# A change to a kernel

A Trainium2 kernel in raw Bass. Each change is traced through the code before it is run; then its result is given, and at the end why.

## The inputs

From the reference program:

~~~python
kernel_name = 'mk_adj_preln_d4_adj_r2_1e66c8'
~~~

The reference program's inputs, by name, type and shape:

~~~text
x: float32 [128, 64, 256]
adj: bool [128, 64, 64]
L0_gnn_Wq: float32 [256, 256]
L0_gnn_bq: float32 [256]
L0_gnn_Wk: float32 [256, 256]
L0_gnn_bk: float32 [256]
L0_gnn_Wv: float32 [256, 256]
L0_gnn_bv: float32 [256]
L0_gnn_Wo: float32 [256, 256]
L0_gnn_bo: float32 [256]
L1_gnn_Wq: float32 [256, 256]
L1_gnn_Wk: float32 [256, 256]
L1_gnn_Wv: float32 [256, 256]
L1_gnn_Wo: float32 [256, 256]
L1_gnn_bo: float32 [256]
L2_gnn_W: float32 [4, 256, 256]
L2_gnn_bW: float32 [4, 256]
L2_gnn_attn: float32 [4, 256, 256]
L2_gnn_A_w: float32 [256, 1024]
L2_gnn_fc_w: float32 [256, 256]
L2_gnn_g1_w: float32 [256, 256]
L2_gnn_g2_w: float32 [256, 256]
L2_gnn_gbias: float32 [256]
L3_gnn_map_w: float32 [256, 256]
L3_gnn_map_b: float32 [256]
L3_gnn_q_w: float32 [256, 256]
L3_gnn_q_b: float32 [256]
L3_gnn_k_w: float32 [256, 256]
L3_gnn_k_b: float32 [256]
L3_gnn_gcn_map_w: float32 [256, 256]
L3_gnn_gcn_map_b: float32 [256]
L3_gnn_gcn_W: float32 [32, 32]
~~~

## The kernel

This version passes the check below. Parts that the changes do not touch are left out, as marked.

~~~python
from contextlib import ExitStack
import numpy as np
import concourse.bass as bass
from concourse import mybir
ALU = mybir.AluOpType
ACT = mybir.ActivationFunctionType
AX = mybir.AxisListType
F32 = mybir.dt.float32
F32R = mybir.dt.float32r
BF16 = mybir.dt.bfloat16
U8 = mybir.dt.uint8
P = 128
S = 64
D = 256
KC = D // P
PAIRS = 2
TOK = PAIRS * P
NB = TOK // S
# ... lines 19 to 24 left out
        self.sem, self.per_group, self.base = sem, per_group, 0
    def layer_done(self, groups):
        self.base += groups * self.per_group
class Group:
    def __init__(self, reg, c):
        self.reg, self.c, self.slot = reg, c, c % 2
    def back(self, k):
        return Group(self.reg, self.c - k)
    def times(self, n):
        return self.c * n if self.reg is None else self.reg * (2 * n) + self.c * n
    def exists(self, groups):
        return self.reg is not None or 0 <= self.c < groups
def after(eng, signal, g, k=None, apart=None):
# ... lines 38 to 48 left out
def after_dma(eng, signals, g, apart=None):
# ... lines 50 to 68 left out
class Core:
    def __init__(self, nc, ctx, groups):
        self.nc, self.ctx, self.groups = nc, ctx, groups
# ... lines 72 to 74 left out
        self.ps = ctx.enter_context(nc.psum_tensor("banks", [P, 8, BANK], F32))
# ... lines 76 to 85 left out
    def once(self, name):
        if name not in self.counters:
            self.counters[name] = Once(self.ctx.enter_context(self.nc.semaphore(name)))
        return self.counters[name]
    def wait_constants(self, eng):
        eng.wait_ge(self.constants_ready.sem, 1)
# ... lines 92 to 100 left out
        self.sem = sem
# ... lines 102 to 108 left out
class LayerNorm:
    def __init__(self, core, ctx, tag, x_dram, want_f32=False):
# ... lines 111 to 116 stand in the diff
        self.var_eps = sb("var_eps", [P, 2, PAIRS])
        self.rstd = sb("rstd", [P, 2, PAIRS])
# ... lines 119 to 131 left out
        self.hT_in_psum = s("hT_in_psum")
        self.hT_hi_ready = s("hT_hi_ready")
# ... lines 134 to 143 stand in the diff
            return
        after_dma(dve, self.x_loaded, g)
        for p in range(PAIRS):
            last = nc.vector.bn_stats(self.stats[:, u, p, :], self.x[:, u, p, :])
        last.then_inc(self.stats_ready.sem, 1)
    def variance(self, dve, g):
        nc, u = self.nc, g.slot
        after(dve, self.stats_ready, g, apart=self.core)
# ... lines 152 to 154 left out
        after(dve, self.mean_var_ready, g)
        after(dve, self.rstd_ready, g.back(2))
# ... lines 157 to 167 stand in the diff
        self.nc.vector.scalar_tensor_tensor(
# ... lines 169 to 174 stand in the diff
        after(act, self.hT_in_psum, g.back(2))
        for p in range(PAIRS):
            last = self.nc.scalar.activation(self.h[:, u, p, :], self.x[:, u, p, :], ACT.Relu,
# ... lines 178 to 183 stand in the diff
                last = self.nc.tensor.transpose(self.core.ps[:, bank, c * TOK + p * P:c * TOK + (p + 1) * P],
# ... lines 185 to 190 stand in the diff
        if self.want_f32:
# ... lines 192 to 197 stand in the diff
                                     self.hT_hi[:, u], ALU.subtract).then_inc(self.hT_lo_ready.sem, 1)
def rows(w):
    return w.rearrange("(c p) n -> p c n", p=P)
def everywhere(b):
    return b.partition_broadcast(P)
def attention_layer(core, tag, x_dram, y_dram, adj, weights, biases, heads, static_mask):
    nc, ps, groups = core.nc, core.ps, core.groups
    HD = D // heads
    HPC = P // HD
    HH = heads // 2
    TP = BANK // (heads * S)
    NT = PAIRS // TP
    VW = HD + 1
    SCALE = float(HD) ** -0.5
    wq, wk, wv, wo = weights
    bq, bk, bv, bo = biases
    ctx = ExitStack()
    with ctx:
        sb = lambda n, shape, dt=F32: ctx.enter_context(nc.sbuf_tensor(f"{tag}_{n}", shape, dt))
        ln = LayerNorm(core, ctx, tag, x_dram)
        w_stage = sb("w_stage", [P, 4, KC, D])
        w_hi = sb("w_hi", [P, 4, KC, D], F32R)
        w_lo = sb("w_lo", [P, 4, KC, D], F32R)
        b_col = sb("b_col", [P, 3, KC])
# ... lines 222 to 241 left out
        allowed_ready = s("allowed_ready")
# ... lines 243 to 267 left out
        B_HT = B_OT = 0
        B_Q, B_K, B_V, B_PROJ = 1, 2, 1, 3
        B_S, B_O = 4, 6
        B_PT = [4, 5] if NT == 2 else [5]
        w_loaded = core.once("setup_loaded_" + tag)
        hi_split = core.once("setup_hi_" + tag)
        lo_split = core.once("setup_lo_" + tag)
        made = core.once("setup_made_" + tag)
        MADE = 4
        n_loads = 4 + (3 if bq is not None else 0) + 1
# ... lines 278 to 283 stand in the diff
                for n, b in enumerate((bq, bk, bv)):
                    sp.dma_start(b_col[:, n], b).then_inc(w_loaded.sem, 16)
            sp.dma_start(bo_row[:], everywhere(bo)).then_inc(w_loaded.sem, 16)
            def step(g):
                if g.exists(groups):
                    ln.load(sp, g)
                    after(sp, mask_ready, g.back(2), apart=core)
                    sp.dma_start(adj_u8[:, g.slot], adj[bass.ds(g.times(TOK), TOK), :]
                                 .rearrange("(p q) t -> q p t", q=P)).then_inc(adj_loaded[g.slot].sem, 16)
                r = g.back(2)
                if r.exists(groups):
                    after(sp, x_bo_ready, r.back(2), apart=core)
                    sp.dma_start(x_res[:, r.slot], tokens_of(x_dram, r)).then_inc(x_res_loaded[r.slot].sem, 16)
                e = g.back(3)
                if e.exists(groups):
                    after(sp, y_ready, e, apart=core)
                    sp.dma_start(tokens_of(y_dram, e), y[:, e.slot]).then_inc(y_stored[e.slot].sem, 16)
            run_steps(sp, step, groups, 3)
            for e in (groups - 2, groups - 1):
                after_dma(sp, y_stored, Group(None, e))
# ... lines 304 to 315 stand in the diff
                    after_dma(pool, adj_loaded, g)
                    after(pool, scores_in_psum, g.back(2), apart=core)
                    if static_mask is None:
                        nc.gpsimd.tensor_scalar(mask[:, g.slot], adj_u8[:, g.slot], -1.0, MASKED,
                                                ALU.add, ALU.mult).then_inc(mask_ready.sem, 1)
                    else:
                        nc.gpsimd.tensor_scalar(allowed[:, g.slot], adj_u8[:, g.slot], -1.0, MASKED,
                                                ALU.add, ALU.mult).then_inc(allowed_ready.sem, 1)
                        after(pool, allowed_ready, g)
                        nc.gpsimd.tensor_tensor(mask[:, g.slot], allowed[:, g.slot],
                                                core.not_eye64[:].unsqueeze(1).to_broadcast([P, PAIRS, S]),
                                                ALU.mult).then_inc(mask_ready.sem, 1)
                r = g.back(2)
                if r.exists(groups):
                    after_dma(pool, x_res_loaded, r)
                    after(pool, y_ready, r.back(2))
                    nc.gpsimd.tensor_tensor(x_bo[:, r.slot], x_res[:, r.slot],
                                            bo_row[:].unsqueeze(1).to_broadcast([P, PAIRS, D]),
                                            ALU.add).then_inc(x_bo_ready.sem, 1)
# ... lines 335 to 340 stand in the diff
            core.wait_constants(act)
            act.wait_ge(made.sem, MADE)
            def step(g):
# ... lines 344 to 356 left out
                if c2.exists(groups):
                    for t in range(NT):
                        after(act, shifted_ready, c2, t + 1)
                        after(act, probT_in_psum, c2.back(2), t + 1)
                        nc.scalar.activation(prob[:, c2.slot, t], shifted[:, c2.slot, t], ACT.Exp,
                                             scale=SCALE).then_inc(prob_ready.sem, 1)
# ... lines 363 to 374 left out
                if b1.exists(groups):
                    after(act, k_in_psum, b1)
                    for hp in range(HPC // 2):
                        r0 = hp * HD
                        for c in range(KC):
                            src = ps[r0:r0 + HD, B_K, c * TOK:(c + 1) * TOK].rearrange("p (b t) -> p b t", b=NB)
                            dst = k_bd[r0:r0 + HD, b1.slot, c, :, hp, :]
                            if bk is not None:
                                last = nc.scalar.activation(dst, src, ACT.Identity, bias=b_col[r0:r0 + HD, 1, c:c + 1],
                                                            scale=1.0)
# ... lines 385 to 389 left out
                if c2.exists(groups):
                    for t in range(NT):
                        after(act, probT_in_psum, c2, t + 1)
                        after(act, o_in_psum, c2.back(2))
                        nc.scalar.activation(probT[:, c2.slot, t], ps[:, B_PT[t], :].rearrange("p (j k) -> p j k", k=P),
                                             ACT.Copy).then_inc(probT_ready.sem, 1)
                if b1.exists(groups):
                    after(act, v_in_psum, b1)
                    after(act, o_in_psum, b1.back(2))
                    for par in range(2):
                        src = ps[0:S, B_V, :].rearrange("q (p j a e) -> q p j a e", p=PAIRS, j=HH, a=2)[:, :, :, par, :]
                        last = nc.scalar.activation(v_bd[par * S:(par + 1) * S, b1.slot, :, 0, :, par, 0:HD], src, ACT.Copy)
                    last.then_inc(v_act_ready.sem, 1)
                if g.exists(groups):
                    after(act, v_in_psum, g.back(2))
                    ln.evacuate_hi(act, g, B_HT)
# ... lines 406 to 411 stand in the diff
                nc.vector.tensor_tensor(w_lo[:, n], w_stage[:, n], w_hi[:, n],
                                        ALU.subtract).then_inc(lo_split.sem, 1)
            core.wait_constants(dve)
            dve.wait_ge(made.sem, MADE)
            def step(g):
                c2, b1, e = g.back(2), g.back(1), g.back(3)
                def softmax_shift(t):
                    bank = ps[:, B_S + t, :].rearrange("p (h t) -> p h t", t=S)
                    after(dve, scores_in_psum, c2, t + 1)
                    nc.vector.reduce_max(smax[:, c2.slot, t], bank, AX.X).then_inc(smax_ready.sem, 1)
# ... lines 422 to 452 left out
                if b1.exists(groups):
                    after(dve, k_in_psum, b1)
                    after(dve, scores_in_psum, b1.back(2))
                    for hp in range(HPC // 2, HPC):
                        r0 = hp * HD
                        src = ps[r0:r0 + HD, B_K, :].rearrange("p (c b t) -> p c b t", c=KC, b=NB)
# ... lines 459 to 467 left out
                    for par in range(2):
                        src = ps[S:P, B_V, :].rearrange("q (p j a e) -> q p j a e", p=PAIRS, j=HH, a=2)[:, :, :, par, :]
# ... lines 470 to 474 left out
                if c2.exists(groups):
                    bank = ps[:, B_O:B_O + PAIRS, 0:heads * VW].rearrange("q p (h e) -> q p h e", h=heads)
                    after(dve, o_in_psum, c2)
                    nc.vector.reciprocal(rz[:, c2.slot], bank[:, :, :, HD]).then_inc(rz_ready.sem, 1)
                    after(dve, rz_ready, c2)
                    after(dve, oT_in_psum, c2.back(2))
                    for p in range(PAIRS):
                        last = nc.vector.tensor_tensor(
                            o[:, c2.slot, p].rearrange("q (h e) -> q h e", h=heads), bank[:, p, :, 0:HD],
                            rz[:, c2.slot, p].unsqueeze(2).to_broadcast([P, heads, HD]), ALU.mult)
                    last.then_inc(o_ready.sem, 1)
                if NT == 2 and g.exists(groups):
                    after(dve, v_in_psum, g.back(2))
                    ln.evacuate_lo(dve, g, B_HT)
# ... lines 489 to 494 stand in the diff
            ident_bf = core.ident_bf
            def weight(n):
                return (w_hi[:, n], w_lo[:, n])
            def project_T(n, src_hi, src_lo, bank):
                for oc in range(KC):
# ... lines 500 to 511 left out
            def step(g):
                c2, b1, e = g.back(2), g.back(1), g.back(3)
                if c2.exists(groups):
                    u = c2.slot
                    for t in range(NT):
# ... lines 517 to 538 left out
                        for pl in range(TP):
                            for b in range(2):
                                pb = (t * TP + pl) * 2 + b
                                for c in range(KC):
                                    col = pl * heads * S + c * HPC * S
# ... lines 544 to 611 left out
    sq = np.arange(S)
# ... lines 613 to 623 left out
    same = np.kron(np.eye(2, dtype=np.float32), np.ones((S, S), np.float32))
# ... lines 625 to 631 left out
    core.ident_bf = ctx.enter_context(nc.sbuf_tensor("ident_bf", [P, P], BF16))
    core.static_mask = ctx.enter_context(nc.sbuf_tensor("static_mask", [P, ns], BF16))
    core.minus_half = ctx.enter_context(nc.sbuf_tensor("minus_half", [P, 16], F32))
    core.ident = c[:, 0:P]
    core.eye64 = c[:, P:P + S]
    core.not_eye64 = c[:, P + S:2 * P]
    core.same_batch = c[:, 2 * P:3 * P]
    loaded = core.once("constants_loaded")
    core.waits_passed = core.once("waits_passed")
    core.constants_ready = core.once("constants_ready")
    with nc.Block() as block:
        @block.sync
        def _(sp):
            sp.dma_start(c[:], const).then_inc(loaded.sem, 16)
        @block.vector
        def _(dve):
            dve.wait_ge(loaded.sem, 16)
            nc.vector.memset(core.minus_half[:], -0.5)
            nc.vector.tensor_copy(core.ident_bf[:], c[:, 0:P])
            nc.vector.tensor_copy(core.static_mask[:], c[:, 3 * P:n]).then_inc(core.constants_ready.sem, 1)
def gated_graph_layer(core, x_dram, y_dram, adj, w, b):
    nc, ps, groups = core.nc, core.ps, core.groups
    heads, HD = 8, D // 8
    HPC, HH = P // HD, heads // 2
    VW = HD + 1
    NT = PAIRS
    SCALE = float(HD) ** -0.5
    THRESHOLD = 0.1
    ctx = ExitStack()
    with ctx:
        sb = lambda n, shape, dt=F32: ctx.enter_context(nc.sbuf_tensor(f"l3_{n}", shape, dt))
        ln = LayerNorm(core, ctx, "l3", x_dram)
        w_stage = sb("w_stage", [P, 5, KC, D])
        block_w = sb("block_w", [P, P])
        w_hi = sb("w_hi", [P, 4, KC, D], F32R)
        w_lo = sb("w_lo", [P, 4, KC, D], F32R)
        b_col = sb("b_col", [P, 4, KC])
        qk_bias = sb("qk_bias", [P, 2, KC])
        m_bias = sb("m_bias", [P, D])
        sem_bias = sb("sem_bias", [P, D])
# ... lines 672 to 721 left out
        used = ln.used + ["x_res_loaded", "adj_loaded", "y_stored", "mask_ready", "keep_ready", "q_in_psum", "k_in_psum",
                          "v_in_psum", "m_in_psum", "q_ready", "m_ready", "m_sq_ready", "norm_sq_ready", "norm_cl_ready",
                          "r_norm_ready", "n_ready", "nT_in_psum", "nT_ready", "n_bd_ready", "k_bd_act_ready",
                          "v_dve_ready", "scores_in_psum_of_2", "smax_ready_of_2", "shifted_ready_of_2",
# ... lines 726 to 731 stand in the diff
        hi_split = core.once("setup_hi_l3")
        preset = core.once("setup_preset_l3")
        made = core.once("setup_made_l3")
        PRESET, MADE = 5, 6
        W_MAP, W_QT, W_KT, W_MAPT, W_GMAP = range(5)
# ... lines 737 to 742 stand in the diff
                sp.dma_start(b_col[:, i], b[name]).then_inc(w_loaded.sem, 16)
            sp.dma_start(m_bias[:], everywhere(b["map_row"])).then_inc(w_loaded.sem, 16)
            sp.wait_ge(zeroed.sem, 1)
            for i in range(HPC):
                sp.dma_start(block_w[i * HD:(i + 1) * HD, i * HD:(i + 1) * HD], w["gcn_WT"]).then_inc(w_loaded.sem, 16)
            def step(g):
                if g.exists(groups):
                    ln.load(sp, g)
                    after(sp, mask_ready, g.back(2), apart=core)
                    after(sp, keep_ready, g.back(2), apart=core)
                    sp.dma_start(adj_u8[:, g.slot], adj[bass.ds(g.times(TOK), TOK), :]
                                 .rearrange("(p q) t -> q p t", q=P)).then_inc(adj_loaded[g.slot].sem, 16)
                r = g.back(2)
                if r.exists(groups):
                    after(sp, y_ready, r.back(2), apart=core)
                    sp.dma_start(x_res[:, r.slot], tokens_of(x_dram, r)).then_inc(x_res_loaded[r.slot].sem, 16)
                e = g.back(3)
                if e.exists(groups):
                    after(sp, y_ready, e, apart=core)
                    sp.dma_start(tokens_of(y_dram, e), y[:, e.slot]).then_inc(y_stored[e.slot].sem, 16)
            run_steps(sp, step, groups, 3)
            for e in (groups - 2, groups - 1):
                after_dma(sp, y_stored, Group(None, e))
# ... lines 766 to 771 stand in the diff
            pool.wait_ge(preset.sem, 3)
            nc.gpsimd.memset(v_bd[0:S, :, :, :, :, 0, HD:VW], 1.0).then_inc(preset.sem, 1)
            nc.gpsimd.memset(v_bd[S:P, :, :, :, :, 1, HD:VW], 1.0).then_inc(preset.sem, 1)
            core.wait_constants(pool)
            def step(g):
                if g.exists(groups):
                    ln.root(pool, g)
                b1 = g.back(1)
                if b1.exists(groups):
                    u = b1.slot
                    after(pool, norm_cl_ready, b1)
                    after(pool, n_ready, b1.back(2))
                    nc.gpsimd.tensor_tensor(r_norm[:, u], norm_cl[:, u], core.minus_half[:, 0:PAIRS * heads],
                                            ALU.pow).then_inc(r_norm_ready.sem, 1)
                    after(pool, r_norm_ready, b1)
                    after(pool, nT_in_psum, b1.back(2))
                    nc.gpsimd.tensor_tensor(n[:, u], m[:, u], r_norm[:, u].unsqueeze(2).to_broadcast([P, PAIRS * heads, HD]),
                                            ALU.mult).then_inc(n_ready.sem, 1)
# ... lines 790 to 797 stand in the diff
            core.wait_constants(act)
            act.wait_ge(preset.sem, PRESET)
            act.wait_ge(made.sem, MADE)
            def step(g):
                c2, b1 = g.back(2), g.back(1)
                def exponentials(i):
# ... lines 804 to 806 left out
                    nc.scalar.activation(prob[:, c2.slot, i], shifted[:, c2.slot, i], ACT.Exp,
                                         scale=SCALE).then_inc(prob_ready.sem, 1)
# ... lines 809 to 851 left out
                if g.exists(groups):
                    after(act, sem_in_psum, g.back(2))
                    ln.evacuate_hi(act, g, B_HT)
                if c2.exists(groups):
                    evacuate_linkedT(1)
# ... lines 857 to 872 stand in the diff
            def step(g):
                c2, b1, e = g.back(2), g.back(1), g.back(3)
                def softmax_shift(i):
                    u = c2.slot
                    bank = ps[:, B_S + i, :].rearrange("p (h t) -> p h t", t=S)
                    after(dve, scores_in_psum, c2, i + 1)
                    nc.vector.reduce_max(smax[:, u, i], bank, AX.X).then_inc(smax_ready.sem, 1)
                    after(dve, smax_ready, c2, i + 1)
                    after(dve, prob_ready, c2.back(2), i + 1)
                    nc.vector.tensor_tensor(shifted[:, u, i], bank,
                                            smax[:, u, i].unsqueeze(2).to_broadcast([P, heads, S]),
                                            ALU.subtract).then_inc(shifted_ready.sem, 1)
# ... lines 885 to 896 left out
                if e.exists(groups):
                    u = e.slot
                    bank = ps[:, B_O:B_O + PAIRS, 0:heads * VW].rearrange("q p (h e) -> q p h e", h=heads)
# ... lines 900 to 975 left out
                if c2.exists(groups):
# ... lines 977 to 981 left out
                    nc.vector.tensor_tensor(kz[:, u], rz[:, u], keep[:, u].unsqueeze(2).to_broadcast([P, NT, heads]),
                                            ALU.mult).then_inc(kz_steps.sem, 1)
                if g.exists(groups):
                    after(dve, kz_steps, g.back(2))
                    nc.vector.tensor_scalar(keep[:, g.slot], adj_u8[:, g.slot, :, 0], -1.0, 1.0, ALU.mult,
                                            ALU.add).then_inc(keep_ready.sem, 1)
                    after(dve, sem_in_psum, g.back(2))
                    ln.evacuate_lo(dve, g, B_HT)
# ... lines 990 to 1011 stand in the diff
            pe.wait_ge(preset.sem, PRESET)
            pe.wait_ge(made.sem, MADE)
            def weight(i):
                return (w_hi[:, i], w_lo[:, i])
            def project_T(i, g, bank):
# ... lines 1017 to 1109 left out
def graph_attention_layer(core, x_dram, y_dram, w):
    nc, ps, groups = core.nc, core.ps, core.groups
    H = 4
    CH = H * KC
    WC = H * D + H
    THIRDS = ((0, 344), (344, 344), (688, WC - 688))
    ctx = ExitStack()
    with ctx:
        sb = lambda n, shape, dt=F32: ctx.enter_context(nc.sbuf_tensor(f"l2_{n}", shape, dt))
        g_w_hi, g_w_lo = sb("g_w_hi", [P, H, KC, D], F32R), sb("g_w_lo", [P, H, KC, D], F32R)
        wh_w_hi, wh_w_lo = sb("wh_w_hi", [P, KC, WC], F32R), sb("wh_w_lo", [P, KC, WC], F32R)
        aw_hi, aw_lo = sb("aw_hi", [P, CH, D], F32R), sb("aw_lo", [P, CH, D], F32R)
        sq_hi, sq_lo = sb("sq_hi", [P, 3, KC, D], F32R), sb("sq_lo", [P, 3, KC, D], F32R)
# ... lines 1123 to 1131 stand in the diff
        wh = sb("wh", [P, PAIRS, WC])
        c_diag = sb("c_diag", [P, PAIRS, H, S])
        th = sb("th", [P, PAIRS, H, S])
        a_bd = sb("a_bd", [P, PAIRS, H, 2, S])
        cat_hi, cat_lo = sb("cat_hi", [P, CH, TOK], F32R), sb("cat_lo", [P, CH, TOK], F32R)
# ... lines 1137 to 1148 left out
        g_in_psum, g_ready = s("g_in_psum", H), s("g_ready", H)
# ... lines 1150 to 1164 left out
        B_HT = B_YT = 0
        B_G, B_WH, B_HF = (1, 2, 3, 1), (2, 3, 1, 2, 3, 1), 2
        B_GATE, B_S = 3, 4
        B_HP, B_HA = (5, 6, 5, 6), 7
        zeroed = core.once("setup_zeroed_l2")
        halves = lambda bank: ps[:, bank, :].rearrange("p (c t) -> p c t", c=KC)
        block = ctx.enter_context(nc.Block())
        @block.sync
        def _(sp):
            def step(g):
                if g.exists(groups):
                    ln.load(sp, g)
                b1 = g.back(1)
                if b1.exists(groups):
                    after(sp, adj_ready, b1.back(2), apart=core)
                    sp.dma_start(adj_u8[:, b1.slot], w["adjT"][bass.ds(b1.times(TOK), TOK), :]
                                 .rearrange("(p q) t -> q p t", q=P)).then_inc(adj_loaded[b1.slot].sem, 16)
                r = g.back(2)
                if r.exists(groups):
                    after(sp, y_ready, r.back(2), apart=core)
                    sp.dma_start(x_res[:, r.slot], tokens_of(x_dram, r)).then_inc(x_res_loaded[r.slot].sem, 16)
                e = g.back(3)
                if e.exists(groups):
                    after(sp, y_ready, e, apart=core)
                    sp.dma_start(tokens_of(y_dram, e), y[:, e.slot]).then_inc(y_stored[e.slot].sem, 16)
            run_steps(sp, step, groups, 3)
            for e in (groups - 2, groups - 1):
                after_dma(sp, y_stored, Group(None, e))
        @block.gpsimd
        def _(pool):
            nc.gpsimd.memset(a_bd[:], 0.0).then_inc(zeroed.sem, 1)
            pool.wait_ge(zeroed.sem, 1)
            def step(g):
                c2, b1 = g.back(2), g.back(1)
                if g.exists(groups):
                    ln.root(pool, g)
                if c2.exists(groups):
                    after(pool, th_ready, c2)
                    after(pool, hp_in_psum, c2.back(1))
                    nc.gpsimd.tensor_tensor(a_bd[0:S, :, :, 0, :], th[0:S],
                                            adj[0:S, c2.slot].unsqueeze(2).to_broadcast([S, PAIRS, H, S]),
                                            ALU.mult).then_inc(a_pool_ready.sem, 1)
                if b1.exists(groups):
                    after_dma(pool, adj_loaded, b1)
                    after(pool, a_dve_ready, b1.back(2), apart=core)
                    nc.gpsimd.tensor_scalar(adj[:, b1.slot], adj_u8[:, b1.slot], 1.0, None,
                                            ALU.mult).then_inc(adj_ready.sem, 1)
                    after(pool, wh_ready, b1)
                    after(pool, scores_in_psum, b1.back(1))
                    for p in range(PAIRS):
                        last = nc.gpsimd.tensor_tensor(
                            c_diag[:, p], wh[:, p, H * D:WC].unsqueeze(2).to_broadcast([P, H, S]),
                            core.eye64[:].unsqueeze(1).to_broadcast([P, H, S]), ALU.mult)
                    last.then_inc(c_diag_ready.sem, 1)
            run_steps(pool, step, groups, 2)
# ... lines 1220 to 1339 left out
        def _(pe):
            pe.wait_ge(zeroed.sem, 1)
            def step(g):
# ... lines 1343 to 1431 left out
                if b1.exists(groups):
                    after(pe, wh_ready, b1, 4)
                    product_T(B_HF, [((sq_hi[:, 0], sq_lo[:, 0]), hT, KC)]).then_inc(hf_in_psum.sem, 1)
                if c2.exists(groups):
# ... lines 1436 to 1438 left out
                    product_T(B_GATE, [((sq_hi[:, 1], sq_lo[:, 1]), (hf_hi[:, c2.slot], hf_lo[:, c2.slot]), KC),
                                       ((sq_hi[:, 2], sq_lo[:, 2]), (ha_hi, ha_lo), KC)]).then_inc(gate_in_psum.sem, 1)
                if g.exists(groups):
                    after(pe, y_ready, g.back(3))
# ... lines 1443 to 1449 stand in the diff
    CH = H * KC
# ... lines 1451 to 1558 stand in the diff
    with ExitStack() as ctx:
        core = Core(nc, ctx, GROUPS)
        load_constants(core, ctx, a["constants"])
# ... lines 1562 to 1572 left out
def layout(t):
    n = {k: np.ascontiguousarray(v) for k, v in t.items()}
    T = lambda w: np.ascontiguousarray(w.T)
    col = lambda b: np.ascontiguousarray(b.reshape(-1, P).T)
# ... lines 1577 to 1608 left out
~~~

## The check

Each version is built for the chip and then run in the instruction-level simulator with its race detector on. The run must end, and the outputs must be finite and agree with the reference within bounds. A version can fail by a data race, a semaphore race, a deadlock, NaN or inf, wrong values, a read of memory that it has not written, or a refusal by the build. The simulator fills memory that was never written with NaN and refuses most reads of bytes that still belong to an earlier tile.

## Change 1, to the kernel above

~~~diff
--- before.py
+++ after.py
@@ -111,6 +111,7 @@
         nc = core.nc
         sb = lambda n, shape, dt=F32: ctx.enter_context(nc.sbuf_tensor(f"{tag}_{n}", shape, dt))
         self.core, self.nc, self.x_dram, self.want_f32 = core, nc, x_dram, want_f32
+        self.on_first = False
         self.x = sb("x", [P, 2, PAIRS, D])
         self.stats = sb("stats", [P, 2, PAIRS, 6])
         self.mean_var = sb("mean_var", [P, 2, PAIRS, 2])
@@ -134,10 +135,38 @@
         self.hT_lo_ready = s("hT_lo_ready")
         self.used = ["x_loaded", "ln_stats_ready", "ln_mean_var_ready", "ln_var_eps_ready", "ln_rstd_ready",
                      "ln_shift_ready", "ln_h_ready", "hT_in_psum", "hT_hi_ready", "hT_lo_ready"]
+    def is_done(self, g):
+        return g.reg is None and g.c == 0 and not self.on_first
+    def load_first(self, sp):
+        self.on_first = True
+        self.load(sp, Group(None, 0))
+        self.on_first = False
+    def first(self, eng, which, bank=None):
+        g = Group(None, 0)
+        self.on_first = True
+        if which == "dve":
+            self.statistics(eng, g, first=True)
+            self.statistics(eng, g, first=False)
+            self.shifts(eng, g)
+            self.evacuate_lo(eng, g, bank)
+        elif which == "pool":
+            self.core.wait_constants(eng)
+            self.root(eng, g)
+        elif which == "act":
+            self.apply(eng, g)
+            self.evacuate_hi(eng, g, bank)
+        else:
+            self.core.wait_constants(eng)
+            self.transpose(eng, g, bank)
+        self.on_first = False
     def load(self, sp, g):
+        if self.is_done(g):
+            return
         after(sp, self.h_ready, g.back(2), apart=self.core)
         sp.dma_start(self.x[:, g.slot], tokens_of(self.x_dram, g)).then_inc(self.x_loaded[g.slot].sem, 16)
     def statistics(self, dve, g, first):
+        if self.is_done(g):
+            return
         nc, u = self.nc, g.slot
         if not first:
             self.variance(dve, g)
@@ -157,11 +186,15 @@
         nc.vector.tensor_scalar(self.var_eps[:, u], self.mean_var[:, u, :, 1], LN_EPS, None,
                                 ALU.add).then_inc(self.var_eps_ready.sem, 1)
     def root(self, pool, g):
+        if self.is_done(g):
+            return
         after(pool, self.var_eps_ready, g)
         after(pool, self.h_ready, g.back(2))
         self.nc.gpsimd.tensor_tensor(self.rstd[:, g.slot], self.var_eps[:, g.slot], self.core.minus_half[:, 0:PAIRS],
                                      ALU.pow).then_inc(self.rstd_ready.sem, 1)
     def shifts(self, dve, g):
+        if self.is_done(g):
+            return
         u = g.slot
         after(dve, self.rstd_ready, g)
         after(dve, self.h_ready, g.back(2))
@@ -169,6 +202,8 @@
             out=self.shift[:, u], in0=self.mean_var[:, u, :, 0], scalar=-1.0, in1=self.rstd[:, u],
             op0=ALU.mult, op1=ALU.mult).then_inc(self.shift_ready.sem, 1)
     def apply(self, act, g):
+        if self.is_done(g):
+            return
         u = g.slot
         after_dma(act, self.x_loaded, g)
         after(act, self.shift_ready, g)
@@ -178,6 +213,8 @@
                                              bias=self.shift[:, u, p:p + 1], scale=self.rstd[:, u, p:p + 1])
         last.then_inc(self.h_ready.sem, 1)
     def transpose(self, pe, g, bank):
+        if self.is_done(g):
+            return
         after(pe, self.h_ready, g)
         for c in range(KC):
             for p in range(PAIRS):
@@ -185,6 +222,8 @@
                                                 self.h[:, g.slot, p, c * P:(c + 1) * P], self.core.ident)
         last.then_inc(self.hT_in_psum.sem, 1)
     def evacuate_hi(self, act, g, bank):
+        if self.is_done(g):
+            return
         u = g.slot
         src = self.core.ps[:, bank, :].rearrange("p (c t) -> p c t", c=KC)
         after(act, self.hT_in_psum, g)
@@ -192,6 +231,8 @@
             self.nc.scalar.activation(self.hT[:, u], src, ACT.Copy)
         self.nc.scalar.activation(self.hT_hi[:, u], src, ACT.Copy).then_inc(self.hT_hi_ready.sem, 1)
     def evacuate_lo(self, dve, g, bank):
+        if self.is_done(g):
+            return
         u = g.slot
         after(dve, self.hT_hi_ready, g)
         self.nc.vector.tensor_tensor(self.hT_lo[:, u], self.core.ps[:, bank, :].rearrange("p (c t) -> p c t", c=KC),
@@ -278,6 +319,7 @@
         block = ctx.enter_context(nc.Block())
         @block.sync
         def _(sp):
+            ln.load_first(sp)
             for n, w in enumerate((wq, wk, wv, wo)):
                 sp.dma_start(w_stage[:, n], rows(w)).then_inc(w_loaded.sem, 16)
             if bq is not None:
@@ -304,12 +346,13 @@
         @block.gpsimd
         def _(pool):
             nc.gpsimd.memset(k_bd[:], 0.0).then_inc(made.sem, 1)
+            ln.first(pool, "pool")
             nc.gpsimd.memset(v_bd[:], 0.0).then_inc(made.sem, 1)
             pool.wait_ge(made.sem, 2)
             nc.gpsimd.memset(v_bd[0:S, :, :, :, :, 0, HD:VW], 1.0).then_inc(made.sem, 1)
             nc.gpsimd.memset(v_bd[S:P, :, :, :, :, 1, HD:VW], 1.0).then_inc(made.sem, 1)
+            pool.wait_ge(made.sem, MADE)
             pool.wait_ge(w_loaded.sem, 16 * n_loads)
-            core.wait_constants(pool)
             def step(g):
                 if g.exists(groups):
                     ln.root(pool, g)
@@ -335,6 +378,7 @@
             run_steps(pool, step, groups, 2)
         @block.scalar
         def _(act):
+            ln.first(act, "act", B_HT)
             act.wait_ge(w_loaded.sem, 16 * n_loads)
             for n in range(4):
                 nc.scalar.activation(w_hi[:, n], w_stage[:, n], ACT.Copy).then_inc(hi_split.sem, 1)
@@ -406,6 +450,7 @@
             run_steps(act, step, groups, 3)
         @block.vector
         def _(dve):
+            ln.first(dve, "dve", B_HT)
             dve.wait_ge(w_loaded.sem, 16 * n_loads)
             for n in range(4):
                 dve.wait_ge(hi_split.sem, n + 1)
@@ -489,6 +534,7 @@
             run_steps(dve, step, groups, 3)
         @block.tensor
         def _(pe):
+            ln.first(pe, "pe", B_HT)
             pe.wait_ge(lo_split.sem, 4)
             core.wait_constants(pe)
             pe.wait_ge(made.sem, MADE)
@@ -726,6 +772,7 @@
                           "prob_ready_of_2", "z_ready", "cos_in_psum", "linked_ready", "probT_in_psum_of_2",
                           "probT_ready_of_2", "o_in_psum", "kz_steps", "factor_steps", "o_ready", "y_ready"]
         B_HT, B_Q, B_M, B_K, B_SEM, B_S, B_COS, B_O = 0, 1, 2, 1, 2, 3, 5, 6
+        B_FOLD = 1
         w_loaded = core.once("setup_loaded_l3")
         zeroed = core.once("setup_zeroed_l3")
         folded = core.once("setup_folded_l3")
@@ -737,6 +784,7 @@
         block = ctx.enter_context(nc.Block())
         @block.sync
         def _(sp):
+            ln.load_first(sp)
             for i, name in enumerate(("map", "qT", "kT", "mapT", "gmap")):
                 sp.dma_start(w_stage[:, i], rows(w[name])).then_inc(w_loaded.sem, 16)
             for i, name in enumerate(("map", "q", "k", "gmap")):
@@ -766,6 +814,7 @@
         @block.gpsimd
         def _(pool):
             nc.gpsimd.memset(block_w[:], 0.0).then_inc(zeroed.sem, 1)
+            ln.first(pool, "pool")
             nc.gpsimd.memset(k_bd[:], 0.0).then_inc(preset.sem, 1)
             nc.gpsimd.memset(n_bd[:], 0.0).then_inc(preset.sem, 1)
             nc.gpsimd.memset(v_bd[:], 0.0).then_inc(preset.sem, 1)
@@ -790,8 +839,9 @@
             run_steps(pool, step, groups, 1)
         @block.scalar
         def _(act):
+            ln.first(act, "act", B_HT)
             act.wait_ge(folded.sem, 1)
-            for i, bank in ((0, 0), (1, 1), (3, 2)):
+            for i, bank in ((0, B_FOLD), (1, B_FOLD + 1), (3, B_FOLD + 2)):
                 nc.scalar.activation(w_hi[:, i], ps[:, bank, :].rearrange("p (c n) -> p c n", c=KC),
                                      ACT.Copy).then_inc(hi_split.sem, 1)
             nc.scalar.activation(w_hi[:, 2], w_stage[:, W_MAPT], ACT.Copy).then_inc(hi_split.sem, 1)
@@ -857,16 +907,17 @@
             run_steps(act, step, groups, 2)
         @block.vector
         def _(dve):
+            ln.first(dve, "dve", B_HT)
             dve.wait_ge(folded.sem, 1)
-            for j, (i, bank) in enumerate(((0, 0), (1, 1), (3, 2))):
+            for j, (i, bank) in enumerate(((0, B_FOLD), (1, B_FOLD + 1), (3, B_FOLD + 2))):
                 dve.wait_ge(hi_split.sem, j + 1)
                 nc.vector.tensor_tensor(w_lo[:, i], ps[:, bank, :].rearrange("p (c n) -> p c n", c=KC), w_hi[:, i],
                                         ALU.subtract).then_inc(made.sem, 1)
             dve.wait_ge(hi_split.sem, 4)
             nc.vector.tensor_tensor(w_lo[:, 2], w_stage[:, W_MAPT], w_hi[:, 2], ALU.subtract).then_inc(made.sem, 1)
-            nc.vector.tensor_tensor(qk_bias[:], ps[:, 3, 0:2 * KC].rearrange("p (a c) -> p a c", a=2), b_col[:, 1:3],
+            nc.vector.tensor_tensor(qk_bias[:], ps[:, B_FOLD + 3, 0:2 * KC].rearrange("p (a c) -> p a c", a=2), b_col[:, 1:3],
                                     ALU.add).then_inc(made.sem, 1)
-            nc.vector.tensor_copy(sem_bias[:], ps[:, 4, 0:D]).then_inc(made.sem, 1)
+            nc.vector.tensor_copy(sem_bias[:], ps[:, B_FOLD + 4, 0:D]).then_inc(made.sem, 1)
             core.wait_constants(dve)
             dve.wait_ge(preset.sem, PRESET)
             dve.wait_ge(made.sem, MADE)
@@ -990,22 +1041,23 @@
             run_steps(dve, step, groups, 3)
         @block.tensor
         def _(pe):
+            ln.first(pe, "pe", B_HT)
             pe.wait_ge(w_loaded.sem, 16 * (10 + HPC))
             for i, wt in ((0, W_QT), (1, W_KT)):
                 for jc in range(KC):
                     for c in range(KC):
-                        nc.tensor.matmul(ps[:, i, jc * D:(jc + 1) * D], w_stage[:, W_MAP, c, jc * P:(jc + 1) * P],
+                        nc.tensor.matmul(ps[:, B_FOLD + i, jc * D:(jc + 1) * D], w_stage[:, W_MAP, c, jc * P:(jc + 1) * P],
                                          w_stage[:, wt, c, :], start=c == 0, stop=c == KC - 1)
                 for oc in range(KC):
                     for c in range(KC):
-                        nc.tensor.matmul(ps[:, 3, i * KC + oc:i * KC + oc + 1], w_stage[:, wt, c, oc * P:(oc + 1) * P],
+                        nc.tensor.matmul(ps[:, B_FOLD + 3, i * KC + oc:i * KC + oc + 1], w_stage[:, wt, c, oc * P:(oc + 1) * P],
                                          b_col[:, 0, c:c + 1], start=c == 0, stop=c == KC - 1)
             for jc in range(KC):
                 for c in range(KC):
-                    nc.tensor.matmul(ps[:, 2, jc * D + c * P:jc * D + (c + 1) * P],
+                    nc.tensor.matmul(ps[:, B_FOLD + 2, jc * D + c * P:jc * D + (c + 1) * P],
                                      w_stage[:, W_GMAP, c, jc * P:(jc + 1) * P], block_w[:], start=True, stop=True)
             for c in range(KC):
-                last = nc.tensor.matmul(ps[:, 4, c * P:(c + 1) * P], b_col[:, 3, c:c + 1].to_broadcast([P, P]), block_w[:],
+                last = nc.tensor.matmul(ps[:, B_FOLD + 4, c * P:(c + 1) * P], b_col[:, 3, c:c + 1].to_broadcast([P, P]), block_w[:],
                                         start=True, stop=True)
             last.then_inc(folded.sem, 1)
             core.wait_constants(pe)
@@ -1123,9 +1175,9 @@
         v_col = sb("v_col", [P, H, KC])
         wh_bias = sb("wh_bias", [P, WC])
         half_gbias = sb("half_gbias", [P, KC])
-        graph_attention_weights(core, w, g_w_hi, g_w_lo, wh_w_hi, wh_w_lo, aw_hi, aw_lo, sq_hi, sq_lo, v_col,
+        ln = LayerNorm(core, ctx, "l2", x_dram, want_f32=True)
+        graph_attention_weights(core, ln, w, g_w_hi, g_w_lo, wh_w_hi, wh_w_lo, aw_hi, aw_lo, sq_hi, sq_lo, v_col,
                                 wh_bias, half_gbias)
-        ln = LayerNorm(core, ctx, "l2", x_dram, want_f32=True)
         adj_u8 = sb("adj_u8", [P, 2, PAIRS, S], U8)
         adj = sb("adj", [P, 2, PAIRS, S])
         gT = sb("gT", [P, H, KC, TOK])
@@ -1443,7 +1495,7 @@
                     ln.transpose(pe, g, B_HT)
             run_steps(pe, step, groups, 3)
     core.end_layer(used)
-def graph_attention_weights(core, w, g_w_hi, g_w_lo, wh_w_hi, wh_w_lo, aw_hi, aw_lo, sq_hi, sq_lo, v_col, wh_bias,
+def graph_attention_weights(core, ln, w, g_w_hi, g_w_lo, wh_w_hi, wh_w_lo, aw_hi, aw_lo, sq_hi, sq_lo, v_col, wh_bias,
                             half_gbias):
     nc, ps = core.nc, core.ps
     H = 4
@@ -1451,108 +1503,112 @@
     HD = H * D
     with ExitStack() as ctx:
         sb = lambda n, shape, dt=F32: ctx.enter_context(nc.sbuf_tensor(f"l2_stage_{n}", shape, dt))
-        w_nat = sb("w_nat", [P, CH, D])
-        attn = sb("attn", [P, CH, D])
+        wb = sb("wb", [P, CH, D + 1])
         attnT = sb("attnT", [P, CH, D])
         wh_w = sb("wh_w", [P, KC, HD + H])
         aw = sb("aw", [P, CH, D])
         sq = sb("sq", [P, 3, KC, D])
         b_col = sb("b_col", [P, CH])
         gbias = sb("gbias", [P, KC])
-        attn_w = sb("attn_w", [P, CH, D])
-        vec = sb("vec", [P, 2, CH])
-        loaded = core.once("setup_loaded_l2")
+        attn_wb = sb("attn_wb", [P, CH, D + 1])
+        v_diag = sb("v_diag", [P, H, KC, P])
+        loaded = [core.once("setup_loaded_l2"), core.once("setup_rest_loaded_l2")]
         staged = core.once("setup_staged_l2")
-        y_in_psum, y_out = core.once("setup_attn_w_psum_l2"), core.once("setup_attn_w_l2")
-        g_in_psum = core.once("setup_g_psum_l2")
-        wr_ready = core.once("setup_wr_l2")
-        hi, lo = core.once("setup_hi_l2"), core.once("setup_lo_l2")
-        halves = lambda bank: ps[:, bank, :].rearrange("p (c n) -> p c n", c=KC)
-        B_VEC, B_VEC2 = 4, 5
+        b_placed = core.once("setup_b_placed_l2")
+        attn_wb_in_psum, attn_wb_ready = core.once("setup_attn_wb_psum_l2"), core.once("setup_attn_wb_l2")
+        g_in_psum, g_used = core.once("setup_g_psum_l2"), core.once("setup_g_used_l2")
+        hi, g_hi = core.once("setup_hi_l2"), core.once("setup_g_hi_l2")
+        v_diag_ready = core.once("setup_v_diag_l2")
+        bank = lambda k: 1 + k % 7
         block = ctx.enter_context(nc.Block())
         @block.sync
         def _(sp):
-            for t, name in ((w_nat, "W"), (attnT, "attnT"), (attn, "attn")):
-                sp.dma_start(t[:], rows(w[name])).then_inc(loaded.sem, 16)
-            sp.dma_start(b_col[:], w["b_col"]).then_inc(loaded.sem, 16)
-            sp.dma_start(wh_w[:, :, 0:HD], rows(w["WT"])).then_inc(staged.sem, 16)
-            sp.dma_start(aw[:], rows(w["AwT"])).then_inc(staged.sem, 16)
+            ln.load_first(sp)
+            sp.dma_start(b_col[:], w["b_col"]).then_inc(loaded[0].sem, 16)
+            for i, (h0, h1) in enumerate(((0, 1), (1, H))):
+                sp.dma_start(attnT[:, h0 * KC:h1 * KC], rows(w["attnT"])[:, h0 * KC:h1 * KC]).then_inc(loaded[i].sem, 16)
+                sp.dma_start(wb[:, h0 * KC:h1 * KC, 0:D], rows(w["W"])[:, h0 * KC:h1 * KC]).then_inc(loaded[i].sem, 16)
             for i, name in enumerate(("fcT", "g1T", "g2T")):
                 sp.dma_start(sq[:, i], rows(w[name])).then_inc(staged.sem, 16)
+            sp.dma_start(aw[:], rows(w["AwT"])).then_inc(staged.sem, 16)
+            sp.dma_start(wh_w[:, :, 0:HD], rows(w["WT"])).then_inc(staged.sem, 16)
             sp.dma_start(wh_bias[:, 0:HD], everywhere(w["b"])).then_inc(staged.sem, 16)
             sp.dma_start(gbias[:], w["gbias"]).then_inc(staged.sem, 16)
+        @block.gpsimd
+        def _(pool):
+            ln.first(pool, "pool")
         @block.tensor
         def _(pe):
-            pe.wait_ge(loaded.sem, 64)
-            for h in range(H):
-                for oc in range(KC):
-                    for pc in range(KC):
-                        k = h * KC + pc
-                        nc.tensor.matmul(ps[:, h, oc * D:(oc + 1) * D], attnT[:, k, oc * P:(oc + 1) * P], w_nat[:, k, :],
-                                         start=pc == 0, stop=pc == KC - 1)
-            for i, m in ((0, attn), (1, attnT)):
-                for h in range(H):
-                    for rc in range(KC):
-                        for c in range(KC):
-                            k = h * KC + c
-                            col = i * CH + h * KC + rc
-                            last = nc.tensor.matmul(ps[:, B_VEC, col:col + 1], m[:, k, rc * P:(rc + 1) * P],
-                                                    b_col[:, k:k + 1], start=c == 0, stop=c == KC - 1)
-            last.then_inc(y_in_psum.sem, 1)
-            pe.wait_ge(y_out.sem, H + 1)
-            for h in range(H):
-                for jc in range(KC):
-                    for c in range(KC):
-                        k = h * KC + c
-                        nc.tensor.matmul(ps[:, h, jc * D:(jc + 1) * D], w_nat[:, k, jc * P:(jc + 1) * P], attn_w[:, k, :],
-                                         start=c == 0, stop=c == KC - 1)
-            for i in range(2):
-                for h in range(H):
-                    for jc in range(KC):
-                        for c in range(KC):
-                            k = h * KC + c
-                            col = i * CH + h * KC + jc
-                            nc.tensor.matmul(ps[:, B_VEC2, col:col + 1], w_nat[:, k, jc * P:(jc + 1) * P],
-                                             vec[:, i, k:k + 1], start=c == 0, stop=c == KC - 1)
-            for h in range(H):
+            ln.first(pe, "pe", 0)
+            pe.wait_ge(b_placed.sem, 1)
+            pe.wait_ge(loaded[0].sem, 48)
+            for k in range(CH):
+                h, oc = divmod(k, KC)
+                if h == 1:
+                    pe.wait_ge(loaded[1].sem, 32)
+                if k >= 7:
+                    pe.wait_ge(attn_wb_ready.sem, k - 6)
+                for pc in range(KC):
+                    last = nc.tensor.matmul(ps[:, bank(k), 0:D + 1], attnT[:, h * KC + pc, oc * P:(oc + 1) * P],
+                                            wb[:, h * KC + pc, :], start=pc == 0, stop=pc == KC - 1)
+                last.then_inc(attn_wb_in_psum.sem, 1)
+            for k in range(CH + H):
+                if k < CH:
+                    h, jc = divmod(k, KC)
+                    pe.wait_ge(attn_wb_ready.sem, max((h + 1) * KC, min(CH, CH + k - 6)))
+                else:
+                    h = k - CH
+                if k >= 7:
+                    pe.wait_ge(g_used.sem, k - 6)
                 for c in range(KC):
-                    k = h * KC + c
-                    last = nc.tensor.matmul(ps[:, B_VEC2, 2 * CH + h:2 * CH + h + 1],
-                                            b_col[:, k:k + 1].to_broadcast([P, P]), vec[:, 1, k:k + 1],
+                    cc = h * KC + c
+                    left = wb[:, cc, jc * P:(jc + 1) * P] if k < CH else b_col[:, cc:cc + 1].to_broadcast([P, P])
+                    last = nc.tensor.matmul(ps[:, bank(CH + k), 0:D + 1], left, attn_wb[:, cc, :],
                                             start=c == 0, stop=c == KC - 1)
-            last.then_inc(g_in_psum.sem, 1)
+                last.then_inc(g_in_psum.sem, 1)
         @block.scalar
         def _(act):
-            act.wait_ge(y_in_psum.sem, 1)
-            for h in range(H):
-                nc.scalar.activation(attn_w[:, h * KC:(h + 1) * KC], halves(h), ACT.Copy).then_inc(y_out.sem, 1)
+            ln.first(act, "act", 0)
+            for k in range(CH):
+                act.wait_ge(attn_wb_in_psum.sem, k + 1)
+                nc.scalar.activation(attn_wb[:, k], ps[:, bank(k), 0:D + 1], ACT.Copy).then_inc(attn_wb_ready.sem, 1)
             act.wait_ge(staged.sem, 112)
+            nc.scalar.activation(half_gbias[:], gbias[:], ACT.Copy, scale=0.5)
             nc.scalar.activation(sq_hi[:], sq[:], ACT.Copy).then_inc(hi.sem, 1)
             nc.scalar.activation(aw_hi[:], aw[:], ACT.Copy).then_inc(hi.sem, 1)
-            act.wait_ge(g_in_psum.sem, 1)
-            for h in range(H):
-                nc.scalar.activation(g_w_hi[:, h], halves(h), ACT.Copy).then_inc(hi.sem, 1)
-            act.wait_ge(wr_ready.sem, 1)
-            nc.scalar.activation(wh_w_hi[:], wh_w[:], ACT.Copy).then_inc(hi.sem, 1)
-            nc.scalar.activation(half_gbias[:], gbias[:], ACT.Copy, scale=0.5)
+            nc.scalar.activation(wh_w_hi[:, :, 0:HD], wh_w[:, :, 0:HD], ACT.Copy).then_inc(hi.sem, 1)
+            for k in range(CH):
+                h, jc = divmod(k, KC)
+                act.wait_ge(g_in_psum.sem, k + 1)
+                nc.scalar.activation(g_w_hi[:, h, jc], ps[:, bank(CH + k), 0:D], ACT.Copy)
+                nc.scalar.activation(wh_w_hi[:, jc, HD + h:HD + h + 1], ps[:, bank(CH + k), D:D + 1],
+                                     ACT.Copy).then_inc(g_hi.sem, 1)
         @block.vector
         def _(dve):
-            dve.wait_ge(y_in_psum.sem, 1)
-            nc.vector.tensor_copy(vec[:], ps[:, B_VEC, 0:2 * CH].rearrange("p (i k) -> p i k", i=2)).then_inc(y_out.sem, 1)
-            dve.wait_ge(hi.sem, 1)
-            nc.vector.tensor_tensor(sq_lo[:], sq[:], sq_hi[:], ALU.subtract)
-            dve.wait_ge(hi.sem, 2)
-            nc.vector.tensor_tensor(aw_lo[:], aw[:], aw_hi[:], ALU.subtract)
-            dve.wait_ge(g_in_psum.sem, 1)
-            nc.vector.tensor_copy(v_col[:], ps[:, B_VEC2, 0:CH].rearrange("p (h c) -> p h c", h=H))
-            nc.vector.tensor_copy(wh_bias[:, HD:HD + H], ps[:, B_VEC2, 2 * CH:2 * CH + H])
-            nc.vector.tensor_copy(wh_w[:, :, HD:HD + H],
-                                  ps[:, B_VEC2, CH:2 * CH].rearrange("p (h c) -> p c h", h=H)).then_inc(wr_ready.sem, 1)
+            core.wait_constants(dve)
+            dve.wait_ge(loaded[0].sem, 48)
+            nc.vector.tensor_copy(wb[:, :, D], b_col[:]).then_inc(b_placed.sem, 1)
+            ln.first(dve, "dve", 0)
+            for i, (lo, whole, high) in enumerate(((sq_lo[:], sq[:], sq_hi[:]), (aw_lo[:], aw[:], aw_hi[:]),
+                                                   (wh_w_lo[:, :, 0:HD], wh_w[:, :, 0:HD], wh_w_hi[:, :, 0:HD]))):
+                dve.wait_ge(hi.sem, i + 1)
+                nc.vector.tensor_tensor(lo, whole, high, ALU.subtract)
+            for k in range(CH):
+                h, jc = divmod(k, KC)
+                dve.wait_ge(g_hi.sem, k + 1)
+                src = ps[:, bank(CH + k), :]
+                nc.vector.tensor_tensor(g_w_lo[:, h, jc], src[:, 0:D], g_w_hi[:, h, jc], ALU.subtract)
+                nc.vector.tensor_tensor(wh_w_lo[:, jc, HD + h:HD + h + 1], src[:, D:D + 1],
+                                        wh_w_hi[:, jc, HD + h:HD + h + 1], ALU.subtract).then_inc(g_used.sem, 1)
             for h in range(H):
-                dve.wait_ge(hi.sem, 3 + h)
-                nc.vector.tensor_tensor(g_w_lo[:, h], halves(h), g_w_hi[:, h], ALU.subtract)
-            dve.wait_ge(hi.sem, 3 + H)
-            nc.vector.tensor_tensor(wh_w_lo[:], wh_w[:], wh_w_hi[:], ALU.subtract)
+                dve.wait_ge(g_in_psum.sem, CH + h + 1)
+                src = ps[:, bank(2 * CH + h), :]
+                nc.vector.tensor_copy(wh_bias[:, HD + h:HD + h + 1], src[:, D:D + 1])
+                nc.vector.tensor_tensor(v_diag[:, h], src[:, 0:D].rearrange("p (c j) -> p c j", c=KC),
+                                        core.ident[:].unsqueeze(1).to_broadcast([P, KC, P]),
+                                        ALU.mult).then_inc(v_diag_ready.sem, 1)
+            dve.wait_ge(v_diag_ready.sem, H)
+            nc.vector.reduce_sum(v_col[:], v_diag[:], AX.X)
 def build(nc, a, out):
     hidden = [nc.dram_tensor(f"hidden_{i}", (GROUPS * TOK, D), F32, kind="Internal").ap() for i in range(3)]
     x = [a["x"]] + hidden + [out]
~~~

### Trace

1. The hunks in order.
- LayerNorm: adds `on_first`, `is_done`, `load_first` and `first`. Each stage returns early when `is_done(g)`. Touches x, h, hT, one PSUM bank and the ln semaphores.
- Attention layer: calls `load_first` and `first` on all five queues with B_HT=0. Pool's `wait_constants` moves into `first`, and a wait on `made` for MADE is added.
- l3: the same calls. The fold banks move from 0..4 to 1..5 through B_FOLD.
- l2: `ln` is built before the weight setup and passed in.
- Weight setup: rewritten around `wb` and `attn_wb` (257 columns), `v_diag`, banks 1..7 in rotation, and new semaphores loaded[1], b_placed, attn_wb_in_psum, attn_wb_ready, g_used, g_hi and v_diag_ready.

2. Can group 0 be processed twice or not at all? `is_done` is true only for `reg is None and c == 0` with `on_first` False. `first` sets the flag while emitting, so the five queues emit group 0 once, and the later step for c=0 returns. `exists` accepts any register group, so the g.back(1) to g.back(3) work for negative groups must be kept out by static leading steps. Group 0 is therefore a static group, and the increments per group are unchanged. The body of `run_steps` is left out, but every printed depth is at least 1.

3. Does the chain in `first` cycle?
- sp loads x before anything else.
- dve runs bn_stats, then variance, which ends by incrementing var_eps_ready.
- pool's `root` gives rstd_ready; dve's `shifts` gives shift_ready; act's `apply` gives h_ready; pe's `transpose` gives hT_in_psum; act's `evacuate_hi` gives hT_hi_ready; dve's `evacuate_lo` follows.

Each queue emits its parts in this order. In front of them pool has only a memset, and in l2 dve has a wait on loaded[0], which only sp's DMAs feed. No cycle arises.

4. Constants: `root` reads `minus_half` and `transpose` reads `ident`. Both the "pool" and the "pe" branch of `first` call `wait_constants` beforehand. The act and dve parts printed use no constants. In l2, dve later reads `core.ident` for `v_diag`, after its own `core.wait_constants(dve)`.

5. Attention pool queue: `made` goes to 1 with k_bd and 2 with v_bd. The wait for 2 precedes the two ones-memsets, which bring it to 4. The new wait for MADE=4 is met by those increments ahead of it on the same queue, so it cannot hang. The attention setup splits weights without PSUM, so bank 0 belongs to group 0's hT alone.

6. l3: do folds collide with hT in bank 0? Folds 0 and 1 go to banks 1 and 2, gmap to 3, the qk columns to 4, sem to 5. Readers use `B_FOLD`, `+1`, `+2`, `+3`, `+4` to match. PE may write bank 1 while act and dve read bank 0, which are different banks. The load count is 5+4+1+4 = 14 = 10+HPC with HPC=4. The main steps on pe still wait for `made` 6, which includes both dve bias reads.

7. l2 loads. loaded[0] gets b_col, attnT for head 0 and W for head 0: 48, as waited by dve and pe. loaded[1] gets two DMAs: 32. staged gets three squares, aw, wh_w, wh_bias and gbias: 7·16 = 112, as act waits. Every wait is for the full total, which the Trainium skill's page on DMA requires before the data can be taken as landed.

8. Does `tensor_copy(wb[:, :, D], b_col[:])` race with the loaded[1] DMA into `wb[:, 2:8, 0:D]`? Column 256 against columns 0..255 share no byte. PE reads `wb[:, cc, :]` after b_placed, and heads 1..3 only after loaded[1] reaches 32. The accesses are disjoint, and both writers are waited for.

9. Phase one banks: k=0..6 go to banks 1..7. k=7 returns to bank 1 and waits for attn_wb_ready ≥ 1, which is the evacuation of k=0. Act's activation k waits for attn_wb_in_psum ≥ k+1.

10. Phase two, index 8+k.
- k=0: bank 1+8%7=2, last used by index 1, needing ready ≥ 2. The wait is max(2, min(8,2)) = 2.
- k=1: bank 3, index 2, needs 3; max(2,3) = 3.
- k=3 (h=1): bank 5, index 4, needs 5; max(4,5) = 5.
- k=6 (h=3): bank 1, index 7, needs 8; the wait is 8.
- k=7: bank 2, last used by k=0; g_used ≥ 1.
- k=11: index 19, bank 6, last used by k=4; g_used ≥ 5.

The operand attn_wb of head h needs (h+1)·KC entries, covered by the max. For k ≥ 8, ready had already reached 8 at k=6.

11. Is g_used enough to release a bank that act also reads? Dve waits `g_hi >= k+1`, which act puts on the second of its two reads. ScalarE's queue is strict FIFO by the PSUM page, and the increment sits on an engine instruction. Dve's increment sits on its second subtraction. Act and dve therefore never read the same bank together: act's index 15 in bank 2 can follow only PE's wait for g_used ≥ 1.

12. Could the l2 queues block one another? Act waits for staged 112 before the g evacuations; PE stalls at k=7 until g_used 1; dve waits hi 1, 2, 3 from act and then g_hi. Act needs only g_in_psum 1 to begin, which PE provides. g_used needs to reach 5 and will reach 8. Dve's last loop waits g_in_psum 9..12, which PE supplies.

13. Are the values the same? attnT.T@[W|b] gives attn·W and attn·b. W.T@attn_wb gives G in columns 0..255, and the old `wr` column in column 256, placed at `HD + h` for chunk jc as before. With b broadcast on the left, each row holds bᵀ·attn·W and the scalar bᵀ·attn·b. The old v_col was Wᵀ·attnᵀ·b, the same vector lying along the row. Multiplying by the identity per chunk and summing over j puts entry c·128+p on partition p. The v_diag_ready wait for H=4 orders that sum after its writes. `attn` is no longer needed.

14. Unwritten reads: `wh_w[:, :, HD:]` is never written, but act and dve read only 0:HD. The columns HD+h of wh_w_hi and wh_w_lo come from PSUM for jc 0,1 and h 0..3, all eight. wh_bias's four last columns are written by dve, the rest by DMA.

15. Legality and space. A row of 257 fp32 is 1028 bytes, inside a 2 KiB bank. Each vector operation takes at most one PSUM tensor. Pool touches only SBUF. Staging falls from about 55 KiB to about 51 KiB while ln's roughly 20 KiB now stands beside it; with 66 KiB of l2 weights that is well under 208 KiB, small constants included.

16. No fault found. The riskiest new access is PE's reuse of bank 2 at k=0 of phase two and the reuse from k=7 on. The lines `max((h + 1) * KC, min(CH, CH + k - 6))` and `pe.wait_ge(g_used.sem, k - 6)` close it. The remaining doubt lies in the left-out bodies of `after` and `run_steps`. The forecast is a pass.

Verdict before the run: it passes the check (chance of passing: 83 in 100).

### Result

The version passed the check.

## Why change 1 passed

A near version failed with a data race:

~~~text
RaceCondition: Serialization hazard (Pool instruction with Q7 core 0 writing SBUF partitions 64-79 then Pool instruction with Q7 core 4 writing SBUF partitions 64-79): the earlier instruction is Pool instruction #10 and engine Pool is only synchronized with Pool instructions through #8 when the current instruction issues; two Q7 cores both reading, or both writing, the same 16 SBUF partitions at the same time can corrupt data and hang the Pool engine (seen on trn2 hardware). Make the Pool engine wait for the earlier instruction's completion before it issues the current one.
Earlier instruction:
[cut]
~~~

From that version to this one:

~~~diff
--- before.py
+++ after.py
@@ -352,6 +352,6 @@
             nc.gpsimd.memset(v_bd[0:S, :, :, :, :, 0, HD:VW], 1.0).then_inc(made.sem, 1)
             nc.gpsimd.memset(v_bd[S:P, :, :, :, :, 1, HD:VW], 1.0).then_inc(made.sem, 1)
+            pool.wait_ge(made.sem, MADE)
             pool.wait_ge(w_loaded.sem, 16 * n_loads)
-            core.wait_constants(pool)
             def step(g):
                 if g.exists(groups):
~~~

The passing version could most easily have broken on Pool in the attention layer. `memset(v_bd[S:P, ...])` starts at partition 64, so its Q7 core 0 writes partitions 64-79. An instruction that starts at partition 0 writes those partitions with core 4.

Before the change, Pool's first later work was `root` for group 0. It waited for `var_eps_ready`, which dve raised only after `dve.wait_ge(made.sem, MADE)`, so the memsets were finished. The change moves group 0's `root` ahead of the v_bd memsets, and `is_done` skips it in the step. The next Pool instruction is then the `tensor_scalar` into `mask` or `allowed`, held only by `after_dma(pool, adj_loaded, g)`, constants and loads, none of which follows from the memset.

The near version lacked `pool.wait_ge(made.sem, MADE)`. Its message says the earlier instruction is #10 and Pool is synchronized only through #8. That fits the wait for 2 covering the full v_bd memset and leaving the two ones-memsets open. The pair is likely the `v_bd[S:P]` memset and that `tensor_scalar`. The wait for 4 covers both.

The rule that two cores must not write the same 16 partitions at once comes from the message. The Trainium skill's GPSIMD page says that consecutive Pool instructions are no barrier between cores.

The trace in hindsight. The forecast was right, but the trace missed the deciding risk. Step 5 met `pool.wait_ge(made.sem, MADE)` and asked only whether it could hang. It did not ask what the wait orders, nor that skipping group 0's `root` removes the old indirect wait through dve. Step 16 named the PSUM bank reuse as riskiest; that reuse is sound.

Step 15 is slightly off: it gives thousands of bytes as KiB. The printed shapes come to about 54 KiB of staging before, 50 KiB after and 64 KiB of l2 weights, and its conclusion stands. These recounts hold: 48, 32 and 112 for the loads, 14 in l3, and the waits 2, 3, 5, 8 with g_used 1 and 5.

Step 2 rested on the left-out `run_steps`, and every cross-group wait on the left-out bodies of `after` and `after_dma`. The pass settles those doubts for the simulator only; the chip is not run.

To carry over. When work is moved ahead of a Pool setup whose memsets start at different partitions, check which wait now separates the last memset from the next Pool instruction, since the moved work may have carried that order through another engine.
